# A change to a kernel

A Trainium2 kernel in Tile. Each change is traced through the code before it is run; then its result is given, and at the end why.

## The inputs

From the reference program:

~~~python
kernel_name = 'mk_xattn_ffn_d1_seqx_r2_9b4629'
~~~

The reference program's inputs, by name, type and shape:

~~~text
x: float32 [8, 1024, 512]
ctx_768: float32 [8, 64, 384]
L0_xattn_Wq: float32 [512, 512]
L0_xattn_Wk: float32 [384, 512]
L0_xattn_Wv: float32 [384, 512]
L0_xattn_Wo: float32 [512, 512]
L0_xattn_bo: float32 [512]
L0_ffn_w_gate: float32 [2048, 512]
L0_ffn_w_up: float32 [2048, 512]
L0_ffn_w_down: float32 [512, 2048]
~~~

## The kernel

This version passes the check below. Parts that the changes do not touch are left out, as marked.

~~~python
from contextlib import ExitStack
import concourse.bass as bass
import concourse.tile as tile
from concourse import mybir
from concourse.bass import ts
from concourse.masks import make_identity
from concourse._compat import with_exitstack
F32 = mybir.dt.float32
BF16 = mybir.dt.bfloat16
U16 = mybir.dt.uint16
FP8 = mybir.dt.float8e4
AF = mybir.ActivationFunctionType
ALU = mybir.AluOpType
AX = mybir.AxisListType
PSUM = bass.MemoryType.PSUM
ET = mybir.EngineType
ALL = {ET.PE, ET.Activation, ET.DVE, ET.Pool, ET.SP}
P = 128
HEADS = 8
EPS = 1e-5
CLIP = 1e-5
MAGIC = 12582912.0
# ... lines 23 to 37 left out
):
    nc = tc.nc
    B, S, D = x.shape
    L, C = context.shape[1:]
    FF = w_gate.shape[0]
    ND = D // P
    NC = C // P
    NF = FF // P
    NS = FF // 512
    BL = B * L
    NT = S // P
    NQ = NT // 2
    NU = B * NT
    LEAD = 6
    HALF = FF // 2
    assert D == 512 and L * 2 == P and D == HEADS * 64 and BL == 512
    const = ctx.enter_context(tc.tile_pool(name="const", bufs=1))
    apool = ctx.enter_context(tc.tile_pool(name="apool", bufs=1))
    small = ctx.enter_context(tc.tile_pool(name="small", bufs=4))
    fpool = ctx.enter_context(tc.tile_pool(name="fpool", bufs=2))
    psum = ctx.enter_context(tc.tile_pool(name="psum", bufs=1, space=PSUM))
    ctx.enter_context(tc.manual_schedule(engines=ALL))
    rounds = {"product": [6, 7], "bank": [0, 1, 2, 3, 4, 5], "x": [6], "z": [7], "y": [7]}
    def next_bank(kind, name):
        n = rounds[kind].pop(0)
        rounds[kind].append(n)
        return psum.tile([P, 512], F32, tag=f"bank_{n}", name=name)
    def product(name):
        return next_bank("product", name)
    def bank(name):
        return next_bank("bank", name)
    def transposed(name):
        return bank(name).rearrange("p (n m) -> p n m", n=ND)
    ident = const.tile([P, P], F32, name="ident")
    make_identity(nc, ident)
    six = const.tile([P, 2, P], F32, name="p_sum_6")
    magic = const.tile([P, 1], F32, name="magic")
    nc.vector.memset(magic, MAGIC)
    minus_magic = const.tile([P, 1], F32, name="minus_magic")
    nc.vector.memset(minus_magic, -MAGIC)
    neg_half = const.tile([P, 1], F32, name="neg_half")
    nc.gpsimd.memset(neg_half, -0.5)
    wq_t = const.tile([P, ND, D], F32, name="wq_t")
    wo_sb = const.tile([P, ND, D], F32, name="wo_sb")
    bo_sb = const.tile([P, D], F32, name="bo_sb")
    k_t = const.tile([P, ND, BL], F32, name="k_t")
    v_t = const.tile([P, ND, BL], F32, name="v_t")
    wg_t = const.tile([P, NF, ND // 2, P], U16, name="wg_t")
    arena = const.tile([P, 2 * ND * FF], BF16, name="arena")
    wu_t = arena[:, : ND * FF // 2].bitcast(U16).rearrange("p (n c f) -> p n c f", n=NF, c=ND // 2)
    wd_t = arena[:, ND * FF // 2 :][:, : ND * FF // 2].bitcast(U16)
    wd_t = wd_t.rearrange("p (f d) -> p f d", f=NF // 2)
    sums_room = arena[:, ND * FF :].bitcast(F32).rearrange("p (i n) -> p i n", n=2 * P)
    p_sums = [sums_room[:, i].rearrange("p (c t) -> p c t", c=2) for i in range(4)] + [six]
    value_sums = [
        [sums_room[:, ts(2 + 3 * i + j, 2)] for j in range(3)] for i in range(2)
    ]
    def every_other(pairs, e):
        return pairs.bitcast(FP8).rearrange("p (m e) -> p e m", e=2)[:, e]
    def in_chunks(whole):
        return whole.rearrange("q (c p e) -> q c e p", p=P, e=2)
    def as_chunks(row):
        return row.rearrange("q (c e p) -> q c e p", p=P, e=2)
    score_rooms = [const.tile([P, ND, 512], F32, name=f"score_w_{i}") for i in range(3)]
    value_rooms = [const.tile([P, ND, D], F32, name=f"value_w_{i}") for i in range(3)]
    x_room = const.tile([P, 12 * D], F32, name="x_room")
    ones = x_room[:, 10 * D :][:, :P]
    nc.vector.memset(ones, 1.0)
    ln_room = const.tile([P, 4 * D], F32, name="ln_room")
    room = const.tile([P, 6 * D * 2], F32, name="room")
# ... lines 108 to 113 left out
    LATE = NU - 10
# ... lines 115 to 117 left out
    w_step = const.tile([P, 3], F32, name="w_step")
    w_scale = const.tile([P, 3], F32, name="w_scale")
    x_in = x.rearrange("b (p q r) d -> b q p r d", p=P, q=NQ)
    x_out = out.rearrange("b (p q r) d -> b q p r d", p=P, q=NQ)
    x_tiles = {}
    def load_x(pair):
        t = x_room[:, ts(pair % 6, 2 * D)].rearrange("p (r d) -> p r d", r=2)
        nc.sync.dma_start(out=t, in_=x_in[pair // NQ, pair % NQ])
        x_tiles[pair] = t
    def x_tile(i):
        return x_tiles[i // 2][:, i % 2, :]
    at = 0
    def early(*shape):
        nonlocal at
        n = 2 * shape[0] * shape[1]
        t = arena[:, at : at + n].bitcast(F32).rearrange("p (n d) -> p n d", n=shape[0])
        at += n
        return t
# ... lines 136 to 140 left out
    def transpose_context(c):
        held["context", c] = pt = transposed(f"ctx_tp_{c}")
        for k in range(NC):
            n, d = (0, k) if c == NC else (1 + k, c)
            nc.tensor.transpose(pt[:, k, :], ctx_sb[:, n, ts(d, P)], ident)
    def copy_context(c, copy):
        frm = held["context", c][:, :NC, :]
        if c == NC:
            copy(ctx_t[:, :, : 2 * L], frm)
        else:
            copy(ctx_t[:, c, 2 * L :], frm.rearrange("p n m -> p (n m)"))
    early_cols, late_cols = slice(0, 2 * L), slice(2 * L, BL)
    def project_context(w_sb, j, cols, name):
        pm = bank(f"{name}_{j}")[:, : cols.stop - cols.start]
        for c in range(NC):
            nc.tensor.matmul(
                pm, lhsT=w_sb[:, c, ts(j, P)], rhs=ctx_t[:, c, cols],
                start=(c == 0), stop=(c == NC - 1),
            )
        held[name, j] = pm
    def copy_projected(to, j, cols, name, copy):
        copy(to[:, j, cols], held[name, j])
    def transpose_wq(j):
        held["wq", j] = pt = transposed(f"wq_tp_{j}")
        for n in range(ND):
            nc.tensor.transpose(pt[:, n, :], wq_sb[:, n, ts(j, P)], ident)
    def centre_wq(j):
        row = held["wq", j].rearrange("p n m -> p (n m)")
        st = small.tile([P, 6], F32, tag="st", name=f"st_wq_{j}")
        nc.vector.bn_stats(st, row)
        mv = small.tile([P, 2], F32, tag="mv", name=f"mv_wq_{j}", bufs=8)
        nc.vector.bn_aggr(mv, st)
        nc.vector.tensor_scalar(wq_t[:, j, :], row, mv[:, 0:1], None, ALU.subtract)
    score_w, value_w = {}, {}
    held = {}
    def score_products(two, c):
        for b in (2 * two, 2 * two + 1):
            score_w[b] = score_rooms[b % 3]
        pm = [bank(f"score_ps_{two}_{c}_{h}") for h in range(2)]
        for j in range(ND):
            for h in range(2):
                rows = slice(64 * h, 64 * h + 64)
                nc.tensor.matmul(
                    pm[h][:, ts(j, P)], lhsT=wq_t[rows, j, ts(c, P)],
                    rhs=k_t[rows, j, ts(two, 2 * L)], start=True, stop=True,
                )
        held["score", c] = pm
    def score_copies(two, c, h, copy):
        frm = held["score", c][h].rearrange("p (j b l) -> p b j l", j=ND, b=2)
        for b in range(2):
            to = score_w[2 * two + b][:, c, :].rearrange("p (j h l) -> p h j l", j=ND, h=2)
            copy(to[:, h], frm[:, b])
    def value_products(two, j):
        for b in (2 * two, 2 * two + 1):
            value_w[b] = value_rooms[b % 3]
        pm = [bank(f"value_ps_{two}_{j}_{h}") for h in range(2)]
        for h in range(2):
            rows = slice(64 * h, 64 * h + 64)
            nc.tensor.matmul(
                pm[h], lhsT=v_t[rows, j, ts(two, 2 * L)], rhs=wo_sb[rows, j, :],
                start=True, stop=True,
            )
        held["value", j] = pm
    def value_copies(two, j, h, copy):
        for b in range(2):
            to = value_w[2 * two + b][64 * h : 64 * h + 64, j, :]
            frm = held["value", j][h][64 * b : 64 * b + 64, :]
            if j == 0 and h == 0:
                nc.vector.tensor_tensor(to, frm, bo_sb[64 * b : 64 * b + 64, :], ALU.add)
            else:
                copy(to, frm)
    def norm_stats(src, name, gain):
        mv = mean_var(src, name)
        return mv, inverse_std(mv, name, gain)
    def mean_var(src, name):
        st = small.tile([P, 6], F32, tag="st", name=f"st_{name}")
        nc.vector.bn_stats(st, src)
        mv = small.tile([P, 2], F32, tag="mv", name=f"mv_{name}", bufs=8)
        nc.vector.bn_aggr(mv, st)
        return mv
    def inverse_std(mv, name, gain):
        ve = small.tile([P, 1], F32, tag="ve", name=f"ve_{name}")
        nc.gpsimd.tensor_scalar(ve, mv[:, 1:2], EPS, gain, ALU.add, ALU.mult)
        rs = small.tile([P, 1], F32, tag="rs", name=f"rs_{name}", bufs=8)
        nc.gpsimd.tensor_tensor(rs, ve, neg_half, ALU.pow)
        return rs
    def act_scale(am, steps, name, dq=None):
        step = small.tile([P, 1], F32, tag="step", name=f"step_{name}")
        nc.vector.tensor_scalar(step, am, CLIP, 1.0 / 127.0, ALU.max, ALU.mult)
        scale = small.tile([P, 1], F32, tag="scale", name=f"scale_{name}")
        nc.vector.reciprocal(scale, step)
        if dq is None:
            dq = small.tile([P, 2], F32, tag="dq", name=f"dq_{name}")
        n = steps.shape[1]
        nc.vector.tensor_scalar(dq[:, :n], steps, step, None, ALU.mult)
        return scale, dq
    def split(src, name):
        halves = apool.tile([P, 2, D], U16, tag=f"{name[0]}2", name=f"split_{name}")
        nc.gpsimd.tensor_copy(halves, src.bitcast(U16).rearrange("p (d h) -> p h d", h=2))
        halves_t = apool.tile([P, 2 * ND, P], U16, tag=f"{name[0]}2_t", name=f"split_t_{name}")
        nc.sync.dma_start_transpose(out=halves_t, in_=halves.rearrange("p h d -> p (h d)"))
        return halves_t
    def join(copy, halves_t, name):
        whole = apool.tile(
            [P, ND, P], F32, tag=f"{name[0]}_t", name=f"{name[0]}_t_{name}", bufs=1 + (name[0] == "p")
        )
        copy(
            whole.rearrange("p c t -> p (c t)").bitcast(U16).rearrange("p (m h) -> p h m", h=2),
            halves_t.rearrange("p (h c) t -> p h (c t)", h=2),
        )
        return whole
    class Attention:
        def __init__(self, i):
            self.i, self.b, self.name = i, i // NT, f"a{i}"
        def transpose_x(self):
            self.x = x_tile(self.i)
            self.pt = transposed(f"x_tp_{self.name}")
            for c in range(ND):
                nc.tensor.transpose(self.pt[:, c, :], self.x[:, ts(c, P)], ident)
        def copy_x(self):
            self.x_t = apool.tile([P, ND, P], F32, tag="x_t", name=f"x_t_{self.name}")
            nc.scalar.copy(self.x_t, self.pt)
        def split_x(self):
            self.x = x_tile(self.i)
            self.x2_t = split(self.x, f"x_{self.name}")
        def join_x(self):
            self.x_t = join(nc.scalar.copy, self.x2_t, f"x_{self.name}")
        def split_p(self):
            self.p2_t = split(self.p.rearrange("p h l -> p (h l)"), f"p_{self.name}")
        def join_p(self):
            self.p_t = join(nc.gpsimd.tensor_copy, self.p2_t, f"p_{self.name}")
        def stats(self):
            _, self.rs = norm_stats(x_tile(self.i), self.name, 64.0)
        def scores(self, chunks):
            if chunks[0] == 0:
                self.pm = product(f"scores_{self.name}")
            for c in chunks:
                nc.tensor.matmul(
                    self.pm, lhsT=self.x_t[:, c, :], rhs=score_w[self.b][:, c, :],
                    start=(c == 0), stop=(c == ND - 1),
                )
        def softmax(self, between):
            self.less_maximum()
            self.exponentials()
            between()
            self.sums()
            self.probabilities()
        def less_maximum(self):
            pm = self.pm.rearrange("p (h l) -> p h l", h=HEADS)
            mx = small.tile([P, HEADS], F32, tag="mx", name=f"mx_{self.name}")
            nc.vector.tensor_reduce(mx, pm, AX.X, ALU.max)
            self.p = apool.tile([P, HEADS, L], F32, tag="p", name=f"p_{self.name}", bufs=2)
            nc.vector.tensor_tensor(
                self.p, pm, mx.unsqueeze(2).to_broadcast([P, HEADS, L]), ALU.subtract
            )
        def exponentials(self):
            nc.scalar.activation(self.p, self.p, AF.Exp, scale=self.rs)
        def sums(self):
            sm = small.tile([P, HEADS], F32, tag="sm", name=f"sm_{self.name}")
            nc.vector.tensor_reduce(sm, self.p, AX.X, ALU.add)
            self.rc = small.tile([P, HEADS], F32, tag="rc", name=f"rc_{self.name}")
            nc.vector.reciprocal(self.rc, sm)
        def probabilities(self):
            rc = self.rc.unsqueeze(2).to_broadcast([P, HEADS, L])
            nc.gpsimd.tensor_tensor(self.p, self.p, rc, ALU.mult)
        def transpose_p(self):
            self.pt = transposed(f"p_tp_{self.name}")
            p = self.p.rearrange("p h l -> p (h l)")
            for j in range(ND):
                nc.tensor.transpose(self.pt[:, j, :], p[:, ts(j, P)], ident)
        def copy_p(self):
            self.p_t = apool.tile([P, ND, P], F32, tag="p_t", name=f"p_t_{self.name}", bufs=2)
            nc.scalar.copy(self.p_t, self.pt)
        def output(self, chunks):
            if chunks[0] == 0:
                self.pm = product(f"attn_{self.name}")
            for j in chunks:
                nc.tensor.matmul(
                    self.pm, lhsT=self.p_t[:, j, :], rhs=value_w[self.b][:, j, :],
                    start=(j == 0), stop=(j == ND - 1),
                )
        def residual(self):
            nc.vector.tensor_tensor(self.x, self.pm, self.x, ALU.add)
    def block(b, i, j):
        return value_w[b][:, ts(i, 2), ts(j, 2 * P)]
    def value_sum(b, i):
        s6, s1, s7 = value_sums[b % 2]
        if i == 0:
            nc.gpsimd.tensor_tensor(s6, block(b, 0, 0), block(b, 0, 1), ALU.add)
        elif i == 1:
            nc.gpsimd.tensor_tensor(block(b, 0, 1), block(b, 0, 1), block(b, 1, 1), ALU.subtract)
        elif i == 2:
            nc.gpsimd.tensor_tensor(s1, block(b, 1, 1), s6, ALU.subtract)
        else:
            nc.vector.scalar_tensor_tensor(s7, s1, -1.0, block(b, 1, 0), ALU.mult, ALU.subtract)
    class Pair:
        def __init__(self, i):
            self.tiles = att[2 * i], att[2 * i + 1]
            self.b, self.name, self.banks = self.tiles[0].b, f"pair{i}", {}
        def p(self, t, i):
            return self.tiles[t].p_t[:, ts(i, 2), :]
        def sum(self, i):
            p11, p12, p21, p22 = (self.p(t, i) for t in range(2) for i in range(2))
            a, b, op = (
                (p11, p21, ALU.subtract), (p11, p22, ALU.add), (p11, p12, ALU.add),
                (p22, p12, ALU.subtract), (p21, p22, ALU.add),
            )[i]
            nc.gpsimd.tensor_tensor(p_sums[i], a, b, op)
        def product(self, which):
            s6, s1, s7 = value_sums[self.b % 2]
            p, w, first = {
                "x1": (self.p(0, 0), block(self.b, 0, 1), True),
                "x2": (p_sums[1], s1, False),
                "x3": (self.p(1, 1), s7, False),
                "x4": (p_sums[3], block(self.b, 1, 0), False),
                "z1": (p_sums[0], block(self.b, 0, 0), True),
                "z2": (p_sums[4], s6, False),
                "y": (p_sums[2], block(self.b, 1, 1), True),
            }[which]
            if first:
                self.banks[which[0]] = next_bank(which[0], f"{which[0]}_{self.name}")
            pm = self.banks[which[0]][:, : 2 * P]
            for c in range(2):
                nc.tensor.matmul(
                    pm, lhsT=p[:, c, :], rhs=w[:, c, :], start=first and c == 0,
                    stop=c == 1, skip_group_check=not first,
                )
            t, n, op = {
                "x1": (0, 1, ALU.add), "x2": (1, 1, ALU.add), "x3": (1, 0, ALU.subtract),
                "x4": (0, 0, ALU.subtract), "z1": (1, 0, ALU.subtract), "z2": (1, 1, ALU.add),
                "y": (0, 1, ALU.add),
            }[which]
            to = self.tiles[t].x[:, ts(n, 2 * P)]
            return lambda: nc.vector.tensor_tensor(to, to, pm, op)
    class FeedForward:
        def __init__(self, i):
            self.i, self.name = i, f"f{i}"
            self.last = i == NU - 1
        def stats(self):
            self.x = x_tile(self.i)
            self.mv, self.rs = norm_stats(self.x, self.name, 1.0)
        def normalise(self):
            self.ln = ln_room[:, ts(self.i % 2, D)]
            nc.vector.tensor_scalar(
                self.ln, self.x, self.mv[:, 0:1], self.rs, ALU.subtract, ALU.mult
            )
        def scale_x(self):
            am = small.tile([P, 1], F32, tag="am", name=f"am_x_{self.name}")
            nc.vector.tensor_reduce(am, self.ln, AX.X, ALU.max, apply_absolute_value=True)
            late = late_dq[:, ts(self.i % 8, 2)] if self.i >= LATE else None
            self.scale, self.dq = act_scale(am, w_step[:, 0:2], f"x_{self.name}", late)
        def quantise_x(self):
            self.round_x()
            self.shrink_x()
            self.turn_x()
        def round_x(self):
            nc.scalar.activation(self.ln, self.ln, AF.Identity, bias=magic, scale=self.scale)
        def shrink_x(self):
            self.xq = fpool.tile([P, D], BF16, tag="xq", name=f"xq_{self.name}", bufs=1)
            nc.gpsimd.tensor_scalar(
                as_chunks(self.xq), in_chunks(self.ln), -MAGIC, 1.0, ALU.add, ALU.mult
            )
        def turn_x(self):
            if self.i >= LATE:
                self.xq_t = late_xq_t[:, ts(self.i % 8, ND), :]
            else:
                self.xq_t = fpool.tile([P, ND, P], BF16, tag="xq_t", name=f"xq_t_{self.name}")
            nc.sync.dma_start_transpose(out=self.xq_t, in_=self.xq)
        def gate_up(self, s):
            if s == 0:
                self.h, self.ps = [], {}
                n = 4 if self.last else 2
                self.am = small.tile([P, n], F32, tag="am_h", name=f"am_h_{self.name}")
            if s % 2 == 0:
                self.h.append(h_rooms[(2 * self.i + s // 2) % 3])
            pg = bank(f"g_{self.name}_{s}")
            pu = bank(f"u_{self.name}_{s}")
            for ps, w_t in ((pg, wg_t), (pu, wu_t)):
                for c in range(ND):
                    rhs = w_t[:, ts(s, 4), c // 2, :].bitcast(FP8)
                    nc.tensor.matmul(
                        ps, lhsT=self.xq_t[:, c, :],
                        rhs=rhs.rearrange("p n (f e) -> p n e f", e=2)[:, :, c % 2],
                        start=(c == 0), stop=(c == ND - 1),
                    )
            self.ps[s] = pg, pu
        def intermediate(self, s):
            self.gated(s)
            self.largest(s)
        def gated(self, s):
            pg, pu = self.ps[s]
            h = self.h[s // 2]
            sg = ln_room[:, 2 * D + s % 2 * D :][:, :D]
            nc.scalar.activation(sg, pg, AF.Silu, scale=self.dq[:, 0:1])
            nc.vector.scalar_tensor_tensor(
                h[:, ts(s % 2, 512)], pu, self.dq[:, 1:2], sg, ALU.mult, ALU.mult
            )
        def largest(self, s):
            h = self.h[s // 2]
            if self.last:
                part = h[:, ts(s % 2, 512)]
                nc.vector.tensor_reduce(
                    self.am[:, s : s + 1], part, AX.X, ALU.max, apply_absolute_value=True
                )
            elif s % 2 == 1:
                nc.vector.tensor_reduce(
                    self.am[:, s // 2 : s // 2 + 1], h, AX.X, ALU.max, apply_absolute_value=True
                )
        def scale_h(self):
            am = small.tile([P, 1], F32, tag="am", name=f"am_{self.name}")
            nc.vector.tensor_reduce(am, self.am, AX.X, ALU.max)
            self.scale, self.dq = act_scale(am, w_step[:, 2:3], f"h_{self.name}")
        def quantise_h(self):
            self.hq_t = hq_t_rooms[self.i % 2]
            for i in range(2):
                h = self.h[i]
                nc.scalar.activation(h, h, AF.Identity, bias=magic, scale=self.scale)
                hq = hq_rooms[i]
                nc.gpsimd.tensor_scalar(
                    as_chunks(hq), in_chunks(h), -MAGIC, 1.0, ALU.add, ALU.mult
                )
                nc.sync.dma_start_transpose(out=self.hq_t[:, ts(i, NF // 2), :], in_=hq)
        def output(self):
            pm = product(f"down_{self.name}")
            for f in range(NF):
                nc.tensor.matmul(
                    pm, lhsT=self.hq_t[:, f, :], rhs=every_other(wd_t[:, f // 2, :], f % 2),
                    start=(f == 0), stop=(f == NF - 1),
                )
            nc.vector.scalar_tensor_tensor(
                self.x, pm, self.dq[:, 0:1], self.x, ALU.mult, ALU.add
            )
            pair = self.i // 2
            if self.i == NU - 2:
                nc.sync.dma_start(out=x_out[pair // NQ, pair % NQ][:, 0, :], in_=self.x)
            elif self.i % 2 == 1:
                nc.sync.dma_start(out=x_out[pair // NQ, pair % NQ], in_=x_tiles[pair])
        def quantise_h_last(self):
            self.hq_t = last_hq_t
            h = self.h[0]
            for q in range(2):
                nc.scalar.activation(
                    h[:, ts(q, 512)], h[:, ts(q, 512)], AF.Identity, bias=magic, scale=self.scale
                )
            nc.vector.tensor_scalar(self.h[1], self.h[1], self.scale, MAGIC, ALU.mult, ALU.add)
            nc.vector.tensor_scalar(
                as_chunks(hq_rooms[1]), in_chunks(self.h[1]), -MAGIC, 1.0, ALU.add, ALU.mult
            )
            for q in range(2):
                nc.gpsimd.tensor_scalar(
                    as_chunks(hq_rooms[0][:, ts(q, 512)]), in_chunks(h[:, ts(q, 512)]),
                    -MAGIC, 1.0, ALU.add, ALU.mult,
                )
            for i in (1, 0):
                nc.sync.dma_start_transpose(
                    out=self.hq_t[:, ts(i, NF // 2), :], in_=hq_rooms[i]
                )
# ... lines 498 to 521 left out
    def load_chunk(n):
        i, c = divmod(n, 4)
        w = weights[i][0]
        t = spare[places[i][c]]
        if i < 2:
            nc.sync.dma_start(
                out=t.rearrange("p (n d) -> p n d", d=D),
                in_=w[ts(c, 4 * P), :].rearrange("(n p) d -> p n d", p=P),
            )
        else:
            nc.sync.dma_start(out=t, in_=w[ts(c, P), :])
        chunks[i, c] = t
    sums = [small.tile([P, 4], F32, tag=f"wsum_{i}", name=f"wsum_{i}", bufs=1) for i in range(3)]
    unused = arena[:, 6 * NC * D :][:, :2048]
    def chunk_sum(n, on_scalar):
        i, c = divmod(n, 4)
        t, to = chunks[i, c], sums[i][:, c : c + 1]
        if on_scalar:
            nc.scalar.activation(unused, t, AF.Abs, accum_out=to)
        else:
            nc.vector.tensor_reduce(to, t, AX.X, ALU.add, apply_absolute_value=True)
    def weight_total(i):
        held["total", i] = small.tile([P, 1], F32, tag="wtot", name=f"wtot_{i}")
        nc.vector.tensor_reduce(held["total", i], sums[i], AX.X, ALU.add)
    def spread_total(i):
        held["mean", i] = pm = product(f"wtot_ps_{i}")
        nc.tensor.matmul(pm[:, 0:1], lhsT=ones, rhs=held["total", i], start=True, stop=True)
    def weight_scale(i):
        nc.vector.tensor_scalar(
            w_step[:, i : i + 1], held["mean", i][:, 0:1], 1.0 / (FF * D), CLIP, ALU.mult, ALU.max
        )
        nc.vector.reciprocal(w_scale[:, i : i + 1], w_step[:, i : i + 1])
    rounded_by = {}
    def part(n):
        return chunks[n // 8, n % 8 // 2][:, ts(n % 2, 1024)]
    def round_half(n, where):
        scale = w_scale[:, n // 8 : n // 8 + 1]
        rounded_by[n] = where
        if where == "a":
            nc.scalar.activation(part(n), part(n), AF.Identity, bias=magic, scale=scale)
        else:
            engine = nc.vector if where == "v" else nc.gpsimd
            engine.tensor_scalar(part(n), part(n), scale, MAGIC, ALU.mult, ALU.add)
    def shrink_half(n):
        tag = ("x2", "p2", "x2_t", "p2_t")[n % 4]
        held["half", n] = wq = apool.tile([P, 2 * D], BF16, tag=tag, name=f"wq_{n}")
        if rounded_by[n] == "a":
            nc.gpsimd.tensor_scalar(wq, part(n), -MAGIC, 1.0, ALU.add, ALU.mult)
        else:
            held["half", n] = signs = wq[:, :D].bitcast(FP8)
            nc.scalar.activation(signs, part(n), AF.Sign, bias=minus_magic, saturate=False)
    def clip_half(n):
        wq = held["half", n]
        clipped = apool.tile([P, 2 * D], FP8, tag="clipped", name=f"clipped_{n}", bufs=2)
        held["half", n] = clipped
        nc.vector.tensor_scalar(clipped, wq, -1.0, 1.0, ALU.max, ALU.min, saturate=False)
    def turn_half(n):
        i, c, g = n // 8, n % 8 // 2, n % 2
        w_t = weights[i][1]
        if i < 2:
            to = w_t[:, 4 * c + 2 * g :][:, :2].rearrange("p n c f -> p (n c) f")
        else:
            to = w_t[:, ts(g, 4), ts(c, P)]
        nc.sync.dma_start_transpose(out=to, in_=held["half", n].bitcast(U16))
    att = [Attention(i) for i in range(NU)]
    ffn = [FeedForward(i) for i in range(NU)]
    both = list(range(ND // 2)), list(range(ND // 2, ND))
    every = list(range(ND))
# ... lines 590 to 599 left out
    copies = {"a": nc.scalar.copy, "v": nc.vector.tensor_copy}
    def ffn_stats(part):
        f = ffn[0]
        if part == "a":
            f.x = x_tile(0)
            f.mv = mean_var(f.x, f.name)
        elif part == "b":
            f.rs = inverse_std(f.mv, f.name, 1.0)
        elif part == "c":
            f.normalise()
            f.scale_x()
        else:
            {"d": f.round_x, "e": f.shrink_x, "f": f.turn_x}[part]()
    def keep(table, i, value):
        table[i] = value
# ... lines 615 to 658 left out
    order = """
        load.0 load.1 load.2 load.6 load_x.0 load.3 chunk.0 chunk.1 chunk.2 chunk.3 context.3
        load.4 load.5 copy_context.3.v load_x.1 chunk.4 k.2 k.0 copy_k.2.v k.1 copy_k.0.a k.3
        copy_k.1.v wq.1 copy_k.3.v wq.2 centre_wq.1 wq.3 context.1 context.2 copy_context.1.a
        context.0 centre_wq.2 copy_context.2.a transpose_x.0 copy_context.0.a copy_x.0
        centre_wq.3 wq.0 chunk.5 chunk.6 chunk.7 mean_var.0 load_x.2 v.1 centre_wq.0 v.0
        inverse_std.0 copy_v.1.a v.3 sum.0.a v_late.1 copy_v.3.v mean_var.1 copy_v.0.v
        inverse_std.1 score.3 sum.1.v score.1 score_copies.3.a k_late.0 score_copies.1.a
        score_copies.3.v sum.2.a score_copies.1.v copy_v_late.1.v copy_k_late.0.v score.0
        sum.3.a score.2 score_copies.0.v k_late.3 score_copies.2.v score_copies.2.a total.0
        score_copies.0.a spread.0 v_late.2 copy_k_late.3.a scale.0 round.0.v round.5.a
        round.6.g value.3 mean_var.3 round.4.g shrink.0 round.2.v v_late.3 inverse_std.3
        value_copies.3.a turn.0 value_copies.3.v round.3.a value.0 mean_var.2 sum.4.a scores.0
        value_copies.0.v inverse_std.2 copy_v_late.2.v sum.5.a round.1.v copy_v_late.3.v
        transpose_x.1 maximum.0 sum.6.a v.2 k_late.1 copy_v.2.a sum.7.v exp.0 v_late.0
        copy_x.1 value_copies.0.a scores.1 sums.0 shrink.1 total.1 copy_v_late.0.v
        probabilities.0 mean_var.5 shrink.2 turn.1 copy_k_late.1.v inverse_std.5 round.7.a
        mean_var.4 turn.2 transpose_p.0 transpose_x.2 shrink.3 maximum.1 value.2 copy_p.0
        chunk.8 copy_x.2 inverse_std.4 chunk.9 spread.1 value.1 clip.3 shrink.4 scale.1 turn.3
        scores.2 value_copies.2.a value_copies.1.v round.13.g turn.4 exp.1 shrink.5
        value_copies.2.v value_copies.1.a round.9.g clip.5 shrink.6 transpose_x.3 sums.1
        round.14.g turn.5 attend.0 copy_x.3 maximum.2 probabilities.1 round.12.a turn.6
        round.8.g sum.9.v exp.2 shrink.7 round.15.a scores.3 round.10.g shrink.8 clip.7
        chunk.10 sums.2 round.11.g turn.7 shrink.9 residual.0 probabilities.2 transpose_p.1
        ffn.a shrink.10 chunk.11 transpose_x.4 k_late.2 maximum.3 copy_p.1 copy_x.4 sum.10.v
        exp.3 attend.1 turn.9 shrink.11 turn.8 copy_k_late.2.a sums.3 turn.11 sum.8.v sum.11.a
        probabilities.3 transpose_p.2 turn.10 scores.4 shrink.12 copy_p.2 total.2 residual.1
        shrink.13 clip.12 turn.12 transpose_x.5 maximum.4 shrink.14 spread.2 turn.13 copy_x.5
        scale.2 shrink.15 attend.2 round.21.a round.17.v turn.14 round.16.g clip.15 exp.4
        load_x.3 round.20.g round.22.v turn.15 shrink.16 sums.4 round.18.g transpose_p.3
        turn.16 shrink.17 residual.2 scores.5 ffn.b copy_p.3 round.19.g turn.17 mean_var.6
        shrink.18 probabilities.4 ffn.c turn.18 shrink.19 attend.3 inverse_std.6 round.23.g
        shrink.20 turn.19 maximum.5 ffn.d turn.20 shrink.21 exp.5 transpose_p.4 residual.3
        ffn.e transpose_x.6 copy_p.4 clip.21 ffn.f copy_x.6 sums.5 attend.4 shrink.22 turn.21
        probabilities.5 shrink.23 turn.22 turn.23 residual.4
    """
    for entry in order.split():
        kind, n, *on = entry.split(".")
        kinds[kind](int(n) if n.isdigit() else n, *on)
    loaded = LEAD // 2 + 1
    def quantised(k):
        if k < NU - 11:
            return [k + 1]
        late = {NU - 11: 10, NU - 10: 8, NU - 8: 6, NU - 6: 4}
        if k in late:
            return [NU - late[k], NU - late[k] + 1]
        return [NU - 2] if k == NU - 4 else []
    def downs(k):
        late = NU - 7
        if k < late:
            return [k - 1] if k > 0 else []
        return {late: [], NU - 1: [NU - 3, NU - 2], NU: [NU - 1]}.get(k, [k - 2])
    pairs = [Pair(i) for i in range(NU // 2)]
    rounds["product"] = rounds["bank"]
    for k in range(NU + 1):
        f = ffn[k] if k < NU else None
        a = att[k + LEAD] if k + LEAD < NU else None
        prev = att[k + LEAD - 1] if k == 0 else None
        after = att[k + LEAD + 1] if k + LEAD + 1 < NU else None
        quant, extra = ([ffn[i] for i in quantised(k)] + [None, None])[:2]
        pair = pairs[(k + LEAD - 2) // 2] if 2 <= k <= NU - LEAD + 1 else None
        parts = [("y", "x1", "z1", "x2"), ("x3", "z2", "x4")][k % 2] if pair else ()
        if k % 2 == 0 and loaded < NU // 2:
            load_x(loaded)
            loaded += 1
        if quant:
            quant.stats()
        if k > 0 and a:
            ffn[k - 1].quantise_h()
        if a:
            nc.scalar.preload_act_table(AF.Exp)
        if after:
            if k > 0:
                after.split_x()
            after.stats()
        if a:
            a.scores(every)
        def part(i):
            return pair.product(parts[i]) if i < len(parts) else lambda: None
        def between():
            if k == 0:
                after.copy_x()
            nc.scalar.preload_act_table(AF.Silu)
            read()
            if quant:
                quant.normalise()
        if k == 0:
            prev.transpose_p()
            prev.copy_p()
            after.transpose_x()
        if a:
            read = part(0)
            a.softmax(between)
            a.split_p()
        elif quant:
            quant.normalise()
        if pair and k % 2 == 0:
            pair.sum(3)
            pair.sum(4)
        if prev:
            prev.output(both[0])
        if f:
            f.gate_up(0)
            if not a:
                part(0)()
            f.intermediate(0)
        if prev:
            prev.output(both[1])
            prev.residual()
        part(1)()
        if extra:
            extra.stats()
        if f:
            f.gate_up(1)
        read = part(2)
        if f:
            f.gated(1)
        read()
        if f:
            f.largest(1)
            if not a:
                ffn[k - 1].quantise_h()
        if quant:
            quant.scale_x()
        if extra:
            extra.normalise()
        if k == NU - 3:
            ffn[NU - 1].normalise()
        if f:
            f.gate_up(2)
            f.intermediate(2)
        part(3)()
        if after and k > 0:
            after.join_x()
        if extra:
            extra.scale_x()
        if k == NU - 3:
            ffn[NU - 1].scale_x()
        if f:
            f.gate_up(3)
            f.intermediate(3)
        if a:
            a.join_p()
        for q in (quant, extra, ffn[NU - 1] if k == NU - 3 else None):
            if q:
                q.quantise_x()
        if k == NU - 4:
            ffn[NU - 1].stats()
        if a and k % 2 == 1:
            for i in (2, 0, 1):
                pairs[(k + LEAD) // 2].sum(i)
        for b, step in ((0, k), ((k + LEAD) // NT, (k + LEAD) % NT)):
            if step < 3 and b < B and (b > 0 or step == k):
                for i in ((0, 1), (2,), (3,))[step]:
                    value_sum(b, i)
        if f:
            f.scale_h()
            if f.last:
                f.quantise_h_last()
        if a:
            two, at = divmod(a.i, 2 * NT)
            if two + 1 < B // 2:
                if 8 <= at < 12:
                    score_products(two + 1, at - 8)
                    for h in range(2):
                        score_copies(two + 1, at - 8, h, nc.scalar.copy)
                elif 12 <= at:
                    value_products(two + 1, at - 12)
                    for h in range(2):
                        value_copies(two + 1, at - 12, h, nc.scalar.copy)
        for i in downs(k):
            if i == NU - 1:
                ffn[i].output_last()
            else:
                ffn[i].output()
_INS = [
    "x", "ctx_768", "L0_xattn_Wq", "L0_xattn_Wk", "L0_xattn_Wv", "L0_xattn_Wo", "L0_xattn_bo",
    "L0_ffn_w_gate", "L0_ffn_w_up", "L0_ffn_w_down",
]
_OUTS = [((8, 1024, 512), "float32")]
def kernel(**inputs):
# ... lines 840 to 843 left out
    from concourse.bass_utils import run_bass_kernel_spmd as _run
    nc = _bacc.Bacc("TRN2", target_bir_lowering=False, num_devices=1)
    arrays, args = {}, []
    for name in _INS:
        a = _np.ascontiguousarray(inputs[name])
        arrays[f"in_{name}_dram"] = a
        args.append(nc.dram_tensor(f"in_{name}_dram", a.shape, _mybir.dt.from_np(a.dtype), kind="ExternalInput").ap())
    for i, (shape, dtype) in enumerate(_OUTS):
        dt = _mybir.dt.from_np(_np.dtype(dtype))
        args.append(nc.dram_tensor(f"out_{i}_dram", shape, dt, kind="ExternalOutput").ap())
    with _tile.TileContext(nc) as tc:
        xattn_ffn_kernel(tc, *args)
    r = _run(nc, [arrays], core_ids=[0])
    got = tuple(r.results[0][f"out_{i}_dram"] for i in range(len(_OUTS)))
    return got[0]
~~~

## The check

Each version is built for the chip and then run in the instruction-level simulator with its race detector on. The run must end, and the outputs must be finite and agree with the reference within bounds. A version can fail by a data race, a semaphore race, a deadlock, NaN or inf, wrong values, a read of memory that it has not written, or a refusal by the build. The simulator fills memory that was never written with NaN and refuses most reads of bytes that still belong to an earlier tile. Tile gives a tile its slot at its first write; tiles of one tag take their slots in the order in which the code first writes them, while other ready work may be reordered; a deadlock over slots is found when the kernel is built.

## Change 1, to the kernel above

~~~diff
--- before.py
+++ after.py
@@ -70,7 +70,7 @@
         return bank(name).rearrange("p (n m) -> p n m", n=ND)
     ident = const.tile([P, P], F32, name="ident")
     make_identity(nc, ident)
-    six = const.tile([P, 2, P], F32, name="p_sum_6")
+    six = const.tile([P, 2, P], F32, name="block_sum")
     magic = const.tile([P, 1], F32, name="magic")
     nc.vector.memset(magic, MAGIC)
     minus_magic = const.tile([P, 1], F32, name="minus_magic")
@@ -88,10 +88,10 @@
     wd_t = arena[:, ND * FF // 2 :][:, : ND * FF // 2].bitcast(U16)
     wd_t = wd_t.rearrange("p (f d) -> p f d", f=NF // 2)
     sums_room = arena[:, ND * FF :].bitcast(F32).rearrange("p (i n) -> p i n", n=2 * P)
-    p_sums = [sums_room[:, i].rearrange("p (c t) -> p c t", c=2) for i in range(4)] + [six]
-    value_sums = [
+    block_sums = [sums_room[:, i].rearrange("p (c t) -> p c t", c=2) for i in range(4)] + [six]
+    score_sums, value_sums = (
         [sums_room[:, ts(2 + 3 * i + j, 2)] for j in range(3)] for i in range(2)
-    ]
+    )
     def every_other(pairs, e):
         return pairs.bitcast(FP8).rearrange("p (m e) -> p e m", e=2)[:, e]
     def in_chunks(whole):
@@ -221,7 +221,7 @@
     def inverse_std(mv, name, gain):
         ve = small.tile([P, 1], F32, tag="ve", name=f"ve_{name}")
         nc.gpsimd.tensor_scalar(ve, mv[:, 1:2], EPS, gain, ALU.add, ALU.mult)
-        rs = small.tile([P, 1], F32, tag="rs", name=f"rs_{name}", bufs=8)
+        rs = small.tile([P, 1], F32, tag="rs", name=f"rs_{name}", bufs=12)
         nc.gpsimd.tensor_tensor(rs, ve, neg_half, ALU.pow)
         return rs
     def act_scale(am, steps, name, dq=None):
@@ -242,7 +242,7 @@
         return halves_t
     def join(copy, halves_t, name):
         whole = apool.tile(
-            [P, ND, P], F32, tag=f"{name[0]}_t", name=f"{name[0]}_t_{name}", bufs=1 + (name[0] == "p")
+            [P, ND, P], F32, tag=f"{name[0]}_t", name=f"{name[0]}_t_{name}", bufs=2
         )
         copy(
             whole.rearrange("p c t -> p (c t)").bitcast(U16).rearrange("p (m h) -> p h m", h=2),
@@ -258,7 +258,7 @@
             for c in range(ND):
                 nc.tensor.transpose(self.pt[:, c, :], self.x[:, ts(c, P)], ident)
         def copy_x(self):
-            self.x_t = apool.tile([P, ND, P], F32, tag="x_t", name=f"x_t_{self.name}")
+            self.x_t = apool.tile([P, ND, P], F32, tag="x_t", name=f"x_t_{self.name}", bufs=2)
             nc.scalar.copy(self.x_t, self.pt)
         def split_x(self):
             self.x = x_tile(self.i)
@@ -285,11 +285,15 @@
             between()
             self.sums()
             self.probabilities()
-        def less_maximum(self):
-            pm = self.pm.rearrange("p (h l) -> p h l", h=HEADS)
+        def new_p(self):
+            self.p = apool.tile([P, HEADS, L], F32, tag="p", name=f"p_{self.name}", bufs=2)
+        def less_maximum(self, scores=None):
+            if scores is None:
+                scores = self.pm.rearrange("p (h l) -> p h l", h=HEADS)
+                self.new_p()
+            pm = scores
             mx = small.tile([P, HEADS], F32, tag="mx", name=f"mx_{self.name}")
             nc.vector.tensor_reduce(mx, pm, AX.X, ALU.max)
-            self.p = apool.tile([P, HEADS, L], F32, tag="p", name=f"p_{self.name}", bufs=2)
             nc.vector.tensor_tensor(
                 self.p, pm, mx.unsqueeze(2).to_broadcast([P, HEADS, L]), ALU.subtract
             )
@@ -321,41 +325,36 @@
                 )
         def residual(self):
             nc.vector.tensor_tensor(self.x, self.pm, self.x, ALU.add)
-    def block(b, i, j):
-        return value_w[b][:, ts(i, 2), ts(j, 2 * P)]
-    def value_sum(b, i):
-        s6, s1, s7 = value_sums[b % 2]
-        if i == 0:
-            nc.gpsimd.tensor_tensor(s6, block(b, 0, 0), block(b, 0, 1), ALU.add)
-        elif i == 1:
-            nc.gpsimd.tensor_tensor(block(b, 0, 1), block(b, 0, 1), block(b, 1, 1), ALU.subtract)
-        elif i == 2:
-            nc.gpsimd.tensor_tensor(s1, block(b, 1, 1), s6, ALU.subtract)
-        else:
-            nc.vector.scalar_tensor_tensor(s7, s1, -1.0, block(b, 1, 0), ALU.mult, ALU.subtract)
-    class Pair:
-        def __init__(self, i):
-            self.tiles = att[2 * i], att[2 * i + 1]
-            self.b, self.name, self.banks = self.tiles[0].b, f"pair{i}", {}
-        def p(self, t, i):
-            return self.tiles[t].p_t[:, ts(i, 2), :]
-        def sum(self, i):
-            p11, p12, p21, p22 = (self.p(t, i) for t in range(2) for i in range(2))
-            a, b, op = (
-                (p11, p21, ALU.subtract), (p11, p22, ALU.add), (p11, p12, ALU.add),
-                (p22, p12, ALU.subtract), (p21, p22, ALU.add),
-            )[i]
-            nc.gpsimd.tensor_tensor(p_sums[i], a, b, op)
+    def block(w, i, j):
+        return w[:, ts(i, 2), ts(j, 2 * P)]
+    def weight_sums(w, sums):
+        w11, w12, w21, w22 = (block(w, i, j) for i in range(2) for j in range(2))
+        nc.gpsimd.tensor_tensor(sums[0], w11, w12, ALU.add)
+        nc.gpsimd.tensor_tensor(w12, w22, w12, ALU.subtract)
+        nc.gpsimd.tensor_tensor(sums[1], sums[0], w22, ALU.subtract)
+        nc.gpsimd.tensor_tensor(sums[2], w21, sums[1], ALU.subtract)
+    class Seven:
+        def __init__(self, name, lefts, w, sums):
+            self.name, self.lefts, self.w, self.sums, self.banks = name, lefts, w, sums, {}
+        def left(self, t, i):
+            return self.lefts[t][:, ts(i, 2), :]
+        def add(self, order):
+            p11, p12, p21, p22 = (self.left(t, i) for t in range(2) for i in range(2))
+            for i in order:
+                a, b, op = (
+                    (p11, p21, ALU.subtract), (p11, p22, ALU.add), (p11, p12, ALU.add),
+                    (p12, p22, ALU.subtract), (p21, p22, ALU.add),
+                )[i]
+                nc.gpsimd.tensor_tensor(block_sums[i], a, b, op)
         def product(self, which):
-            s6, s1, s7 = value_sums[self.b % 2]
             p, w, first = {
-                "x1": (self.p(0, 0), block(self.b, 0, 1), True),
-                "x2": (p_sums[1], s1, False),
-                "x3": (self.p(1, 1), s7, False),
-                "x4": (p_sums[3], block(self.b, 1, 0), False),
-                "z1": (p_sums[0], block(self.b, 0, 0), True),
-                "z2": (p_sums[4], s6, False),
-                "y": (p_sums[2], block(self.b, 1, 1), True),
+                "x1": (self.left(0, 0), block(self.w, 0, 1), True),
+                "x2": (block_sums[1], self.sums[1], False),
+                "x3": (self.left(1, 1), self.sums[2], False),
+                "x4": (block_sums[3], block(self.w, 1, 0), False),
+                "z1": (block_sums[0], block(self.w, 0, 0), True),
+                "z2": (block_sums[4], self.sums[0], False),
+                "y": (block_sums[2], block(self.w, 1, 1), True),
             }[which]
             if first:
                 self.banks[which[0]] = next_bank(which[0], f"{which[0]}_{self.name}")
@@ -365,9 +364,36 @@
                     pm, lhsT=p[:, c, :], rhs=w[:, c, :], start=first and c == 0,
                     stop=c == 1, skip_group_check=not first,
                 )
+            return pm
+    class Pair:
+        def __init__(self, i):
+            self.tiles = att[2 * i], att[2 * i + 1]
+            self.b, self.name = self.tiles[0].b, f"pair{i}"
+        def start_scores(self):
+            lefts = [t.x_t for t in self.tiles]
+            self.seven = Seven(f"s_{self.name}", lefts, score_w[self.b], score_sums)
+        def start_output(self):
+            lefts = [t.p_t for t in self.tiles]
+            self.seven = Seven(f"o_{self.name}", lefts, value_w[self.b], value_sums)
+        def scores(self, which):
+            pm = self.seven.product(which)
+            if which == "y":
+                for t in self.tiles:
+                    t.new_p()
+            t, n = {"y": (0, 1), "x1": (0, 1), "z1": (1, 0), "x2": (1, 1)}.get(
+                which, {"x3": (1, 0), "z2": (1, 1), "x4": (0, 0)}.get(which)
+            )
+            to = self.tiles[t].p.rearrange("p h l -> p (h l)")[:, ts(n, 2 * P)]
+            if which in ("y", "z1", "x2", "x4"):
+                return lambda: nc.scalar.copy(to, pm)
+            if which == "x1":
+                return lambda: nc.vector.tensor_tensor(to, to, pm, ALU.subtract)
+            return lambda: nc.vector.tensor_tensor(to, pm, to, ALU.subtract)
+        def output(self, which):
+            pm = self.seven.product(which)
             t, n, op = {
-                "x1": (0, 1, ALU.add), "x2": (1, 1, ALU.add), "x3": (1, 0, ALU.subtract),
-                "x4": (0, 0, ALU.subtract), "z1": (1, 0, ALU.subtract), "z2": (1, 1, ALU.add),
+                "x1": (0, 1, ALU.subtract), "x2": (1, 1, ALU.subtract), "x3": (1, 0, ALU.add),
+                "x4": (0, 0, ALU.add), "z1": (1, 0, ALU.subtract), "z2": (1, 1, ALU.add),
                 "y": (0, 1, ALU.add),
             }[which]
             to = self.tiles[t].x[:, ts(n, 2 * P)]
@@ -695,14 +721,14 @@
     for entry in order.split():
         kind, n, *on = entry.split(".")
         kinds[kind](int(n) if n.isdigit() else n, *on)
-    loaded = LEAD // 2 + 1
+    load_x(4)
     def quantised(k):
         if k < NU - 11:
             return [k + 1]
         late = {NU - 11: 10, NU - 10: 8, NU - 8: 6, NU - 6: 4}
         if k in late:
             return [NU - late[k], NU - late[k] + 1]
-        return [NU - 2] if k == NU - 4 else []
+        return {NU - 5: [NU - 2], NU - 4: [NU - 1]}.get(k, [])
     def downs(k):
         late = NU - 7
         if k < late:
@@ -710,113 +736,140 @@
         return {late: [], NU - 1: [NU - 3, NU - 2], NU: [NU - 1]}.get(k, [k - 2])
     pairs = [Pair(i) for i in range(NU // 2)]
     rounds["product"] = rounds["bank"]
+    FIRST = NT // 2
     for k in range(NU + 1):
         f = ffn[k] if k < NU else None
-        a = att[k + LEAD] if k + LEAD < NU else None
-        prev = att[k + LEAD - 1] if k == 0 else None
-        after = att[k + LEAD + 1] if k + LEAD + 1 < NU else None
         quant, extra = ([ffn[i] for i in quantised(k)] + [None, None])[:2]
-        pair = pairs[(k + LEAD - 2) // 2] if 2 <= k <= NU - LEAD + 1 else None
-        parts = [("y", "x1", "z1", "x2"), ("x3", "z2", "x4")][k % 2] if pair else ()
-        if k % 2 == 0 and loaded < NU // 2:
-            load_x(loaded)
-            loaded += 1
+        alone = att[k + LEAD] if k < 2 else None
+        after = att[k + LEAD + 2] if k + LEAD + 2 < NU else None
+        even = k % 2 == 0
+        scored = pairs[(k + LEAD) // 2] if even and FIRST <= (k + LEAD) // 2 < NU // 2 else None
+        soft = pairs[(k + LEAD - 1) // 2] if not even and FIRST <= (k + LEAD - 1) // 2 < NU // 2 else None
+        joined = pairs[(k + LEAD - 2) // 2] if even and FIRST <= (k + LEAD - 2) // 2 < NU // 2 else None
+        done = pairs[(k + 3) // 2] if not even and 3 <= k < NU - 6 else None
+        if k == NU - 6:
+            done = pairs[-1]
+        if k == 0:
+            prev = att[LEAD - 1]
+            prev.transpose_p()
+            prev.copy_p()
+            att[LEAD + 1].transpose_x()
+            att[LEAD + 1].stats()
         if quant:
             quant.stats()
-        if k > 0 and a:
+        if soft:
+            for t in (1, 0):
+                soft.tiles[t].sums()
+            soft.tiles[1].probabilities()
+        if k > 0 and f:
             ffn[k - 1].quantise_h()
-        if a:
+        if soft:
+            soft.tiles[1].split_p()
+            soft.tiles[0].probabilities()
+        if joined:
+            joined.tiles[0].join_p()
+        if after:
+            after.split_x()
+            after.stats()
+        def part(which):
+            if scored:
+                return scored.scores(which)
+            return done.output(which) if done else lambda: None
+        if alone:
             nc.scalar.preload_act_table(AF.Exp)
-        if after:
-            if k > 0:
-                after.split_x()
-            after.stats()
-        if a:
-            a.scores(every)
-        def part(i):
-            return pair.product(parts[i]) if i < len(parts) else lambda: None
-        def between():
-            if k == 0:
-                after.copy_x()
-            nc.scalar.preload_act_table(AF.Silu)
-            read()
-            if quant:
+            alone.scores(every)
+            def between():
+                if k == 0:
+                    att[LEAD + 1].copy_x()
+                nc.scalar.preload_act_table(AF.Silu)
                 quant.normalise()
+            alone.softmax(between)
+            alone.split_p()
         if k == 0:
-            prev.transpose_p()
-            prev.copy_p()
-            after.transpose_x()
-        if a:
-            read = part(0)
-            a.softmax(between)
-            a.split_p()
-        elif quant:
+            prev.output(both[0])
+        if k == NU - 6:
+            f.gate_up(0)
+        read = part("y")
+        read()
+        part("x1")()
+        if quant and not alone:
             quant.normalise()
-        if pair and k % 2 == 0:
-            pair.sum(3)
-            pair.sum(4)
-        if prev:
-            prev.output(both[0])
+        if soft:
+            soft.tiles[0].split_p()
         if f:
-            f.gate_up(0)
-            if not a:
-                part(0)()
+            if k != NU - 6:
+                f.gate_up(0)
             f.intermediate(0)
-        if prev:
+        if k == 0:
             prev.output(both[1])
             prev.residual()
-        part(1)()
+        part("z1")()
+        part("x2")()
         if extra:
             extra.stats()
         if f:
             f.gate_up(1)
-        read = part(2)
-        if f:
             f.gated(1)
-        read()
+        part("x3")()
+        part("z2")()
         if f:
             f.largest(1)
-            if not a:
-                ffn[k - 1].quantise_h()
         if quant:
             quant.scale_x()
+        if scored:
+            t = scored.tiles[1]
+            t.less_maximum(t.p)
         if extra:
             extra.normalise()
-        if k == NU - 3:
-            ffn[NU - 1].normalise()
+        if not even and 5 + k // 2 < NU // 2:
+            load_x(5 + k // 2)
         if f:
             f.gate_up(2)
             f.intermediate(2)
-        part(3)()
-        if after and k > 0:
+        part("x4")()
+        if after:
             after.join_x()
+        if scored:
+            t = scored.tiles[0]
+            t.less_maximum(t.p)
         if extra:
             extra.scale_x()
-        if k == NU - 3:
-            ffn[NU - 1].scale_x()
         if f:
             f.gate_up(3)
-            f.intermediate(3)
-        if a:
-            a.join_p()
-        for q in (quant, extra, ffn[NU - 1] if k == NU - 3 else None):
+            f.gated(3)
+        for q in (quant, extra):
             if q:
                 q.quantise_x()
-        if k == NU - 4:
-            ffn[NU - 1].stats()
-        if a and k % 2 == 1:
-            for i in (2, 0, 1):
-                pairs[(k + LEAD) // 2].sum(i)
-        for b, step in ((0, k), ((k + LEAD) // NT, (k + LEAD) % NT)):
-            if step < 3 and b < B and (b > 0 or step == k):
-                for i in ((0, 1), (2,), (3,))[step]:
-                    value_sum(b, i)
+        if scored:
+            nc.scalar.preload_act_table(AF.Exp)
+            for t in (1, 0):
+                scored.tiles[t].exponentials()
+            nc.scalar.preload_act_table(AF.Silu)
+        if f:
+            f.largest(3)
+        if soft:
+            soft.tiles[1].join_p()
+        if alone:
+            alone.join_p()
+        if even and 2 <= k < NU - 6 or k == NU - 7:
+            following = pairs[(k + 4) // 2]
+            following.start_output()
+            following.seven.add((2, 0, 1, 3, 4))
+        elif not even and k < NU - 8:
+            following = pairs[(k + LEAD + 1) // 2]
+            following.start_scores()
+            following.seven.add((2, 0, 1, 3, 4))
+        b, at = divmod(k + LEAD + 2, NT)
+        if at == 0 and b < B:
+            weight_sums(score_w[b], score_sums)
+        if k == 2 or at == 4 and b < B:
+            weight_sums(value_w[0 if k == 2 else b], value_sums)
         if f:
             f.scale_h()
             if f.last:
                 f.quantise_h_last()
-        if a:
-            two, at = divmod(a.i, 2 * NT)
+        if k + LEAD < NU:
+            two, at = divmod(k + LEAD, 2 * NT)
             if two + 1 < B // 2:
                 if 8 <= at < 12:
                     score_products(two + 1, at - 8)
~~~

### Trace

1. The hunks, in order.
 - `six` is renamed. `p_sums` becomes `block_sums`. `score_sums` takes rows 4-9 of `sums_room` and `value_sums` rows 10-15.
 - Tag `rs` goes to 12 buffers and tag `x_t` to 2, in `join` and in `copy_x`.
 - `less_maximum` may read `self.p`; `new_p` makes the `p` tile.
 - `weight_sums` and `Seven` replace `value_sum` and the old products, with other signs. `Pair.scores` and `Pair.output` use banks 6 (x) and 7 (y, z).
 - `load_x(4)` replaces `loaded`; `quantised` changes for k = NU-5 and NU-4.
 - The main loop is rewritten around `alone`, `scored`, `soft`, `joined` and `done`.

2. Constants: the output (8, 1024, 512) gives B = 8, NT = 8, NU = 64, FIRST = 4, LEAD = 6.

3. Is the algebra right? The new sums are s0 = w11+w12, w12' = w22-w12, s1 = s0-w22 and s2 = w21-s1.
 - X1 = p11(w22-w12), and y = (p11+p12)w22, so y-X1 = p11w12+p12w22.
 - X2 = p11w11+p22(w11+w12-w22); X3 = p11w11+p22w21; X4 = p11w11+p12w21.
 - X3-Z1 = p21w11+p22w21, and Z2-X2 = p21w12+p22w22.
 - Every sign in `output` (x1, x2, z1 subtract; the others add) and in `scores` (`to - pm` for x1, `pm - to` for x3 and z2) agrees. The algebra is correct.

4. Do the PSUM banks hold? X accumulates in bank 6 with `start` only at x1, and each read is emitted before the next product. Y is read before z1 takes bank 7. A following matmul without `start` adds where the written bits are set, as the Trainium skill's page on PSUM states, and bank 6 receives no other `start` in between. This closes.

5. Are the weights modified or replaced too early? `weight_sums(score_w[b])` runs at k = 8b-8, for b > 1 after that trip's `scored` parts, which are the last pair of b-1. `score_w[0]` stays raw for `alone` (att 6, 7). Room 0 is rewritten from k = 2, after `alone` ended at k = 1. Values: `value_w[0]` is summed at k = 2 and used at k = 3; its room is rewritten from k = 6. A middle batch, `score_w[4]`, is summed at k = 24 and scored from k = 26 to 32, and its room is rewritten at k = 34. These are ordered in the code.

6. The `x_t` slots: att 8 joins at k = 0 into the slot of att 6, and att 9 at k = 1 into that of att 7. `start_scores` at k = 1 takes pairs[4], which are exactly these. At k = 2 att 10 joins after x3, the last reader of att 8. Two buffers suffice.

7. Space. Const is about 183,968 B: 36,448 from `ident` to `v_t`, `wg_t` 8,192, `arena` 32,768, the score and value rooms 49,152, `x_room` 24,576, `ln_room` 8,192, `room` 24,576 and 64 for the two weight scalars. `apool` is now 22,528, `fpool` 3,072 and `small` about 67 x 32 = 2,144. The sum is about 211,712 against about 212,800. Lines 108-117 are left out, so any further allocation is not visible; the printed tiles fit.

8. The `p2_t` tag, one buffer, on odd trips. First trip with `soft`, k = 3: `soft.tiles[1].split_p()` writes `p2_t` for att 9 by a DMA on sync. Later `soft.tiles[0].split_p()` issues a sync DMA into `p2_t` for att 8. Its slot is freed only by `soft.tiles[1].join_p()`, a gpsimd copy placed after `q.quantise_x()`. Until then the sync queue stands at that DMA, since a DMA's wait is taken by the issuing sequencer, as the Trainium skill's DMA page says.

9. Does gpsimd reach `join_p` at k = 3? Before it stand the copy of `split_p` (freed by the earlier DMA) and one `shrink_x` for ffn 4. The `xq` slot was freed by `turn_x` of the preceding trip, which is ahead on sync. So gpsimd reaches `join_p`, the DMA goes on, and `turn_x` follows. With one `quant` there is no cycle.

10. With two, though? `quantised(k)` gives [54, 55] at k = NU-11 = 53, which is odd. There `soft = pairs[(53 + 5) // 2] = pairs[29]` exists (att 58, 59). The queues are:
 - sync: `split_p` DMA of att 58, `load_x(31)`, `turn_x` of 54, `turn_x` of 55;
 - gpsimd: `shrink_x` of 54, `shrink_x` of 55, `join_p` of att 59.
 `xq` has `bufs=1`. `shrink_x` of 55 waits for `turn_x` of 54 to read `xq`. That stands on sync behind the DMA of att 58, which waits for `join_p` of att 59. `join_p` stands on gpsimd behind `shrink_x` of 55. The cycle is closed. `ctx.enter_context(tc.manual_schedule(engines=ALL))` names every engine, so the written order is the queue order. In the old loop `a.join_p()` preceded the quantise loop, and only one split was made per trip.

11. The end of the loop. At k = 56 `start_output` serves pairs[30]. At k = NU-7 = 57, `pairs[(k + 4) // 2]` is 61 // 2 = 30 again. Pair 31 never gets `start_output`; its `seven` is still the one of `start_scores`. At k = 58 `done = pairs[-1]` would multiply `x_t` by `score_w[7]` and add that to x. This alone would give wrong values for tiles 62 and 63.

12. The same block has a slot problem. At k = 57 `soft.tiles[1].join_p()` (att 63) writes a new `p_t` with `bufs=2`, while the adds for pairs[30] after it, also on gpsimd, still read `p_t` of att 61 and 60. The new tile waits for the release of 61 or 60, and both releases wait for adds behind it on the same engine. This is a second cycle.

13. The `p` tag: both `p` tiles of a pair are read by `split_p` on the odd trip, and `new_p` comes in the next even trip. Two buffers suffice.

14. Ranking. Both slot cycles (k = 53 and k = 57) follow from program order on sync and gpsimd and would be met at the build. The wrong product for pair 31 is reached only if those cycles did not stop the build. A deadlock is forecast.

Verdict before the run: it deadlocks (chance of passing: 3 in 100).

### Result

The version deadlocked.

~~~text
DeadlockException: Deadlock detected!
Tile split_t_p_a58_9908 (needed by I-9909, InstDmaTransposeAnt from kernel.py::241) is waiting for a slot of tag 'p2_t' of pool 'apool' (bufs=1); all of that tag's slots are held by split_t_p_a59_9882.
Tile xq_f55_10007 (needed by I-10008, InstTensorScalarPtr from kernel.py::426) is waiting for a slot of tag 'xq' of pool 'fpool' (bufs=1); all of that tag's slots are held by xq_f54_10003.
If the tiles on a line above must be live at the same time, raise bufs= for their tag or give some of them another tag.
  line 907, in kernel: with _tile.TileContext(nc) as tc:
~~~

## Trying a fix

Step 10 found it: `split_t_p_a58` and `xq_f55` are its two waits at k = 53, so `join_p` must precede the shrinks. Steps 11 and 12 also hold; pair 31 needs its sums at k = 58, after `joined.tiles[0].join_p()` makes the `p_t` of att 62.

~~~diff
--- before.py
+++ after.py
@@ -789,4 +789,6 @@
             prev.output(both[0])
         if k == NU - 6:
+            done.start_output()
+            done.seven.add((2, 0, 1, 3, 4))
             f.gate_up(0)
         read = part("y")
@@ -838,4 +840,6 @@
             f.gate_up(3)
             f.gated(3)
+        if soft:
+            soft.tiles[1].join_p()
         for q in (quant, extra):
             if q:
@@ -848,9 +852,7 @@
         if f:
             f.largest(3)
-        if soft:
-            soft.tiles[1].join_p()
         if alone:
             alone.join_p()
-        if even and 2 <= k < NU - 6 or k == NU - 7:
+        if even and 2 <= k < NU - 6:
             following = pairs[(k + 4) // 2]
             following.start_output()
~~~

`join_p` of att 59 now waits only for its own earlier DMA and for PE reads already issued, so the DMA of att 58 and both turns can follow. At k = 57 att 63 takes a `p_t` slot that pair 30 has finished with; at k = 58 att 62 takes the other, then pair 31 gets its sums. No buffer is added. Left-out lines and rounding in the score sums are the remaining risks. Chance of passing: 82 in 100.

The patched version passed the check.

The pass confirms that the patch cures the deadlock (not run on a chip); no run tested the hunks for k = 57 and 58 alone. "must precede the shrinks" is too strong: standing before `shrink_x` of 55 is enough. "Steps 11 and 12 also hold" passes over a slip in step 11. "waits only" leaves out the adds of k = 52, which also read the `p_t` of att 56 and 57; they stand ahead of `join_p` on gpsimd and close no cycle. Pair 31 gets its sums in the same trip as its products, where the other pairs get them a trip ahead.

## Why change 1 failed

With one slot per `bufs=1` tag and a fixed order per engine, the reader that frees a slot may not be queued behind a waiter on a slot which that reader holds up. The rule comes from the code and the message. The original made one `split_p` per trip, and for its slot of `p2_t` its DMA waited only for the `a.join_p()` of the trip before, which was ahead of both shrinks on gpsimd.

On a chip. The build stops while the instructions are being ordered, so no program exists and nothing reaches a chip.

The trace in hindsight. The forecast of a deadlock was right, and step 10 decided it.

False steps:
- Step 6: "x3, the last reader of att 8". `x3` takes `left(1, 1)`, att 9; the products read att 8 directly only in x1. The join still follows both.
- Step 10: "only one split was made per trip". The old loop also called `after.split_x()`; one `split_p` is meant.
- Step 11: "would multiply `x_t` by `score_w[7]`". Only x1 and x3 take `x_t`; the other five take `block_sums`, refilled from pair 30's `p_t`.

The faults of steps 11 and 12 were never run by themselves. The patched version has neither: no block sums are made at k = 57, and pair 31 is started at k = 58, after both of its joins. Step 7 rested partly on left-out lines.

To carry over. When a change to a manually scheduled loop makes a fill wait for a slot of its tag, list the queue of each engine involved, on the irregular trips too. Check that no reader that must free the slot is queued behind the waiting fill, or behind an instruction that this fill holds up, directly or through another tag's slot.
